# A change to a kernel

A Trainium2 kernel in Tile for eight cores. Each change is traced through the code before it is run; then its result is given, and at the end why.

## The kernel

This version passes the check below.

~~~python
import ml_dtypes
import numpy as np
import concourse.bass as bass
import concourse.tile as tile
from concourse import mybir
from contextlib import ExitStack
F32 = mybir.dt.float32
BF = mybir.dt.bfloat16
I32 = mybir.dt.int32
I16 = mybir.dt.int16
ALU = mybir.AluOpType
ACT = mybir.ActivationFunctionType
AX = mybir.AxisListType
NEG = -1.0e30
K0 = 10
def input_shard_spec():
    return {"x": (("core_a", "core_b", "hbm"), None, None)}
def bc(ap, n):
    return ap.unsqueeze(len(ap.shape)).broadcast_to(list(ap.shape) + [n])
def bmid(ap, n):
    return ap.unsqueeze(1).broadcast_to([ap.shape[0], n, ap.shape[1]])
def kernel(tc, ins, outs):
    nc = tc.nc
    V, S, G, T, D = nc.vector, nc.scalar, nc.gpsimd, nc.tensor, nc.sync
    out = outs[0]
    with ExitStack() as es:
        cp = es.enter_context(tc.sbuf_pool(name="const", bufs=1))
        wp = es.enter_context(tc.sbuf_pool(name="work", bufs=1))
        w2 = es.enter_context(tc.sbuf_pool(name="work2", bufs=2))
        xin = cp.tile([128, 8, 64], BF, name="xin")
        D.dma_start(out=xin[:], in_=ins["x"].rearrange("b (p t) f -> p (b t) f", t=8))
        eye = np.eye(128)
        rows = np.arange(128)
        g2r, br, tr = rows // 64, rows // 8 % 8, rows % 8
        cst = np.concatenate(
            [eye, np.triu(np.ones((128, 128)), 1)]
            + [eye * 2**t for t in range(8)]
            + [((br == B) * 1.0)[:, None] * (g2r[:, None] == g2r) * (tr[:, None] == tr) for B in range(8)],
            axis=1,
        ).astype(ml_dtypes.bfloat16)
        c1 = nc.inline_tensor(np.ascontiguousarray(cst[:, :256]), name="c1")
        c2 = nc.inline_tensor(np.ascontiguousarray(cst[:, 256:]), name="c2")
        con = cp.tile([128, 256], BF, name="con")
        S.dma_start(out=con[:], in_=c1[:, :])
        idb = con[:, 0:128]
        trib = con[:, 128:256]
        con2 = cp.tile([128, 2, 8, 128], BF, name="con2")
        idp = con2[:, 0]
        sel = con2[:, 1]
        Hn = cp.tile([128, 8, 64], BF, name="Hn")
        S.dma_start(out=Hn[:], in_=ins["L0_gnn_H"].rearrange("(p t) e -> p t e", t=8))
        adjn = cp.tile([128, 8, 1024], BF, name="adjn", tag="adjn")
        adjv = ins["adj"].rearrange("(p t) m -> p t m", t=8)
        for q in range(2):
            D.dma_start(out=adjn[q * 64 : (q + 1) * 64], in_=adjv[q * 64 : (q + 1) * 64])
        w0 = cp.tile([64, 64], BF, name="w0")
        S.dma_start(out=w0[:], in_=ins["L0_gnn_W"][:, :])
        wcat = cp.tile([64, 130], BF, name="wcat")
        S.dma_start(out=wcat[:, 66:130], in_=ins["L0_gnn_W_ind"][:, :])
        avec = cp.tile([64, 3], BF, name="avec")
        for i, k in enumerate(["L0_gnn_a_node", "L0_gnn_a_gn", "L0_gnn_a_ge"]):
            S.dma_start(out=avec[:, i : i + 1], in_=ins[k].rearrange("(p o) -> p o", o=1))
        fcW = cp.tile([64, 128], BF, name="fcW")
        D.dma_start(out=fcW[:], in_=ins["L0_gnn_fcW"][:, :])
        fcbb = cp.tile([128, 2], BF, name="fcbb")
        D.dma_start(out=fcbb[:, 0:1], in_=ins["L0_gnn_fcb"].rearrange("(p o) -> p o", o=1))
        D.dma_start(out=fcbb[:, 1:2], in_=ins["L0_gnn_av"].rearrange("(p o) -> p o", o=1))
        D.dma_start(out=con2[:].rearrange("p a b c -> p (a b c)"), in_=c2[:, :])
        w1 = cp.tile([64, 64], BF, name="w1")
        D.dma_start(out=w1[:], in_=ins["L1_gnn_W"][:, :])
        a1 = cp.tile([64, 2], BF, name="a1")
        for i in range(2):
            D.dma_start(out=a1[:, i : i + 1], in_=ins["L1_gnn_a"][i * 64 : (i + 1) * 64].rearrange("(p o) -> p o", o=1))
        w2g = cp.tile([64, 2, 64], BF, name="w2g")
        D.dma_start(out=w2g[:], in_=ins["L2_gnn_net_params"].rearrange("(l f g) -> f l g", l=2, f=64))
        wpad = cp.tile([128, 2, 8, 128], BF, name="wpad")
        wo = cp.tile([128, 8, 64], BF, name="wo")
        bh8 = cp.tile([8, 128], BF, name="bh8")
        bo1 = cp.tile([1, 64], BF, name="bo1")
        G.memset(wpad[0:64, 1], 0.0)
        G.memset(wpad[64:128, 0], 0.0)
        for g2 in range(2):
            D.dma_start(out=wpad[g2 * 64 : (g2 + 1) * 64, g2], in_=ins["L3_gnn_Wh"].rearrange("h c d -> c h d"))
        D.dma_start(out=wo[:], in_=ins["L3_gnn_W_out"].rearrange("(h d) c -> d h c", h=8))
        D.dma_start(out=bh8[:], in_=ins["L3_gnn_bh"][:, :])
        D.dma_start(out=bo1[:], in_=ins["L3_gnn_b_out"].rearrange("(o c) -> o c", o=1))
        onesb = cp.tile([128, 128], BF, name="onesb")
        G.memset(onesb[:], 1.0)
        onesf = cp.tile([1, 128], F32, name="onesf")
        G.memset(onesf[:], 1.0)
        idf = cp.tile([128, 128], F32, name="idf")
        V.tensor_copy(out=idf[:], in_=idb)
        X = cp.tile([128, 8, 64], F32, name="X")
        adjn_v = adjn[:].rearrange("p t (m s) -> p t s m", s=8)
        adjT = cp.tile([128, 8, 1024], BF, name="adjT")
        def layernorm(src, relu_nat=False):
            st = w2.tile([128, 8, 6], F32, name="ln_st", tag="ln_st")
            for t in range(8):
                V.bn_stats(out=st[:, t, :], in_=src[:, t, :])
            dd = w2.tile([128, 8], F32, name="ln_d", tag="ln_d")
            V.tensor_tensor(out=dd[:], in0=st[:, :, 1], in1=st[:, :, 4], op=ALU.subtract)
            vv = w2.tile([128, 8], F32, name="ln_v", tag="ln_v")
            V.tensor_tensor(out=vv[:], in0=st[:, :, 2], in1=st[:, :, 5], op=ALU.add)
            mn = w2.tile([128, 8], F32, name="ln_m", tag="ln_m")
            V.tensor_tensor(out=mn[:], in0=st[:, :, 1], in1=st[:, :, 4], op=ALU.add)
            V.scalar_tensor_tensor(out=dd[:], in0=dd[:], scalar=16.0, in1=dd[:], op0=ALU.mult, op1=ALU.mult)
            V.tensor_scalar(out=mn[:], in0=mn[:], scalar1=0.5, scalar2=None, op0=ALU.mult)
            xc = wp.tile([128, 8, 64], F32, name="ln_x", tag="s2b")
            G.tensor_tensor(out=xc[:], in0=src[:], in1=bc(mn[:], 64), op=ALU.subtract)
            V.tensor_tensor(out=vv[:], in0=vv[:], in1=dd[:], op=ALU.add)
            V.tensor_scalar(out=vv[:], in0=vv[:], scalar1=1.0 / 64, scalar2=1e-5, op0=ALU.mult, op1=ALU.add)
            y = w2.tile([128, 8], F32, name="ln_y", tag="ln_y")
            V.tensor_scalar(out=y[:].bitcast(I32), in0=vv[:].bitcast(I32), scalar1=-0.5, scalar2=float(0x5F3759DF), op0=ALU.mult, op1=ALU.add)
            u = w2.tile([128, 8], F32, name="ln_u", tag="ln_u")
            for _ in range(2):
                V.tensor_tensor(out=u[:], in0=y[:], in1=y[:], op=ALU.mult)
                V.scalar_tensor_tensor(out=u[:], in0=u[:], scalar=-0.5, in1=vv[:], op0=ALU.mult, op1=ALU.mult)
                V.scalar_tensor_tensor(out=y[:], in0=u[:], scalar=1.5, in1=y[:], op0=ALU.add, op1=ALU.mult)
            h = w2.tile([128, 8, 64], BF, name="ln_h", tag="ln_h")
            V.tensor_tensor(out=h[:], in0=xc[:], in1=bc(y[:], 64), op=ALU.mult)
            return h
        def transp(ps, src, name, relu):
            o = w2.tile([64, 1024], BF, name=name, tag="hT")
            for hf in range(2):
                for t in range(hf * 4, hf * 4 + 4):
                    T.transpose(ps[:, t * 128 : (t + 1) * 128], src[:, t, :], idb)
                sl = slice(hf * 512, hf * 512 + 512)
                if hf == 0:
                    S.activation(out=o[:, sl], in_=ps[:, sl], func=ACT.Relu if relu else ACT.Copy)
                elif relu:
                    V.tensor_scalar(out=o[:, sl], in0=ps[:, sl], scalar1=0.0, scalar2=None, op0=ALU.max)
                else:
                    V.tensor_copy(out=o[:, sl], in_=ps[:, sl])
            return o
        esA = ExitStack()
        pa = esA.enter_context(tc.psum_pool(name="pa", bufs=1))
        pb = esA.enter_context(tc.psum_pool(name="pb", bufs=3))
        pg = esA.enter_context(tc.psum_pool(name="pg", bufs=1))
        pt = esA.enter_context(tc.psum_pool(name="pt", bufs=1))
        pq = esA.enter_context(tc.psum_pool(name="pq", bufs=1))
        def psA(shape, dt=F32):
            return pa.tile(shape, dt, name="psa", tag="a")
        def psB(shape, dt=F32):
            return pb.tile(shape, dt, name="psb", tag="b")
        def psG(shape, dt=F32):
            return pg.tile(shape, dt, name="psg", tag="g")
        def psT(shape, dt=F32):
            return pt.tile(shape, dt, name="pst", tag="t")
        def psQ(shape, dt=F32):
            return pq.tile(shape, dt, name="psq_", tag="q")
        def adjT_tile(tm):
            ps = psT([128, 8, 128], BF)
            for t in range(8):
                T.transpose(ps[:, t, :], adjn_v[:, t, tm, :], idb)
            S.copy(out=adjT[:, tm, :].rearrange("p (t n) -> p t n", t=8), in_=ps[:])
        h = layernorm(xin)
        hT = transp(psB([64, 1024], BF), h, "hT0", True)
        mk = cp.tile([128, 8, 64], BF, name="mk")
        V.tensor_scalar(out=mk[:], in0=Hn[:], scalar1=0.0, scalar2=None, op0=ALU.is_gt)
        ps = psB([64, 1024], BF)
        for t in range(8):
            T.transpose(ps[:, t * 128 : (t + 1) * 128], mk[:, t, :], idb)
        mT = cp.tile([64, 1024], BF, name="mT")
        S.copy(out=mT[:], in_=ps[:])
        ps = psB([64, 64], BF)
        T.transpose(ps[:], w0[:], idb[:64, :64])
        w0T = cp.tile([64, 64], BF, name="w0T")
        V.tensor_copy(out=w0T[:], in_=ps[:])
        ps = psB([64, 4])
        T.matmul(ps[:, 0:2], lhsT=w0T[:], rhs=avec[:, 0:2], start=True, stop=True)
        V.tensor_copy(out=wcat[:, 0:64], in_=w0[:])
        V.tensor_copy(out=wcat[:, 64:65], in_=ps[:, 1:2])
        V.tensor_copy(out=wcat[:, 65:66], in_=ps[:, 0:1])
        ps = psA([64, 1024])
        for c in range(2):
            T.matmul(ps[:, c * 512 : (c + 1) * 512], lhsT=trib[0:64, 0:64], rhs=mT[:, c * 512 : (c + 1) * 512], start=True, stop=True)
        rk = cp.tile([64, 1024], BF, name="rk")
        V.scalar_tensor_tensor(out=rk[:], in0=ps[:], scalar=1.0, in1=mT[:], op0=ALU.add, op1=ALU.mult)
        oh = cp.tile([128, K0, 1024], BF, name="oh", tag="p20")[0:64]
        for k in range(K0):
            V.tensor_scalar(out=oh[:, k, :], in0=rk[:], scalar1=float(k + 1), scalar2=None, op0=ALU.is_equal)
        hW = cp.tile([128, 8, 65], BF, name="hW")
        hwi = cp.tile([128, 8, 65], BF, name="hwi")
        G.memset(hW[:, :, 64:65], 1.0)
        G.memset(hwi[:, :, 64:65], 1.0)
        hWf = wp.tile([128, 64, 8], BF, name="hWf")
        gs = cp.tile([128, 8, 2], F32, name="gs")
        for tq in range(3):
            n = 3 if tq < 2 else 2
            ps = psB([128, 3, 130])
            for i in range(n):
                t = tq * 3 + i
                T.matmul(ps[:, i, :], lhsT=hT[:, t * 128 : (t + 1) * 128], rhs=wcat[:], start=True, stop=True)
            V.tensor_copy(out=gs[:, tq * 3 : tq * 3 + n, :], in_=ps[:, :n, 64:66])
            V.tensor_copy(out=hW[:, tq * 3 : tq * 3 + n, 0:64], in_=ps[:, :n, 0:64])
            S.copy(out=hwi[:, tq * 3 : tq * 3 + n, 0:64], in_=ps[:, :n, 66:130])
            S.copy(out=hWf[:, :, tq * 3 : tq * 3 + n].rearrange("p f t -> p t f"), in_=ps[:, :n, 0:64])
        def gmax(col, name):
            m1 = wp.tile([128, 1], F32, name=name + "1")
            V.reduce_max(out=m1[:], in_=col, axis=AX.X)
            ps = psB([1, 128])
            T.transpose(ps[:], m1[:], idf[:])
            m2 = wp.tile([1, 1], F32, name=name + "2")
            V.reduce_max(out=m2[:], in_=ps[:], axis=AX.X)
            ps = psB([128, 1])
            T.matmul(ps[:], lhsT=onesf[:], rhs=m2[:], start=True, stop=True)
            m3 = wp.tile([128, 1], F32, name=name + "3")
            V.tensor_scalar(out=m3[:], in0=ps[:], scalar1=-1.0, scalar2=None, op0=ALU.mult)
            return m3
        sn = wp.tile([128, 8], F32, name="sn")
        V.scalar_tensor_tensor(out=sn[:], in0=gs[:, :, 1], scalar=0.2, in1=gs[:, :, 1], op0=ALU.mult, op1=ALU.max)
        c0 = gmax(sn[:], "c0")
        wn = wp.tile([128, 8], F32, name="wn")
        S.activation(out=wn[:], in_=sn[:], func=ACT.Exp, bias=c0[:])
        mw = wp.tile([128, 8, 64], BF, name="mw")
        V.tensor_tensor(out=mw[:], in0=mk[:], in1=bc(wn[:], 64), op=ALU.mult)
        ps = psB([64, 65])
        for t in range(8):
            T.matmul(ps[:], lhsT=mw[:, t, :], rhs=hW[:, t, :], start=(t == 0), stop=(t == 7))
        D0 = wp.tile([64, 2], F32, name="D0")
        V.tensor_copy(out=D0[:, 0:1], in_=ps[:, 64:65])
        V.reciprocal(out=D0[:, 1:2], in_=ps[:, 64:65])
        ha = wp.tile([64, 2, 64], F32, name="ha")
        agg = ha[:, 1, :]
        V.tensor_scalar(out=agg, in0=ps[:, 0:64], scalar1=D0[:, 1:2], scalar2=None, op0=ALU.mult)
        aggx = cp.tile([64, 64], BF, name="aggx")
        S.copy(out=aggx[:], in_=agg)
        he = wp.tile([64, 64], F32, name="he")
        S.activation(out=he[:], in_=agg, func=ACT.Exp)
        V.tensor_scalar(out=he[:], in0=he[:], scalar1=1.0, scalar2=-1.0, op0=ALU.min, op1=ALU.add)
        V.tensor_tensor(out=ha[:, 0, :], in0=agg, in1=he[:], op=ALU.max)
        ps = psB([64, 2, 64])
        for i in range(2):
            T.transpose(ps[:, i, :], ha[:, i, :], idf[:64, :64])
        haT = wp.tile([64, 2, 64], BF, name="haT")
        V.tensor_copy(out=haT[:], in_=ps[:])
        fcb = cp.tile([128, 2], F32, name="fcb")
        V.tensor_copy(out=fcb[:], in_=fcbb[:])
        ps = psB([128, 64])
        T.matmul(ps[:], lhsT=fcW[:], rhs=haT[:, 0, :], start=True, stop=True)
        th = wp.tile([128, 64], BF, name="th")
        S.activation(out=th[:], in_=ps[:], func=ACT.Tanh, bias=fcb[:, 0:1])
        ps = psB([64, 2])
        T.matmul(ps[:, 1:2], lhsT=haT[:, 1, :], rhs=avec[:, 2:3], start=True, stop=True)
        T.matmul(ps[:, 0:1], lhsT=th[:], rhs=fcbb[:, 1:2], start=True, stop=True)
        scx = wp.tile([64, 5], BF, name="scx")
        G.memset(scx[:, 4:5], 1.0)
        V.tensor_copy(out=scx[:, 0:2], in_=ps[:])
        V.tensor_tensor(out=scx[:, 2:4], in0=ps[:], in1=scx[:, 0:2], op=ALU.subtract)
        psS = psB([128, 8, K0, 5])
        for t in range(8):
            for k in range(K0):
                T.matmul(psS[:, t, k, :], lhsT=oh[:, k, t * 128 : (t + 1) * 128], rhs=scx[:], start=True, stop=True)
        sc = wp.tile([128, 8, K0, 5], F32, name="sc")
        V.tensor_copy(out=sc[:], in_=psS[:])
        lo = wp.tile([128, 8, K0, 2], F32, name="lo")
        V.tensor_tensor(out=lo[:], in0=sc[:, :, :, 0:2], in1=sc[:, :, :, 2:4], op=ALU.add)
        be = wp.tile([128, 8, K0], F32, name="be")
        V.tensor_tensor(out=be[:], in0=lo[:, :, :, 1], in1=bc(gs[:, :, 0], K0), op=ALU.add)
        S.activation(out=be[:], in_=be[:], func=ACT.Tanh, scale=0.5)
        lgt = wp.tile([128, 8, K0], F32, name="lgt")
        V.tensor_scalar(out=lgt[:], in0=sc[:, :, :, 4], scalar1=1.0e9, scalar2=-1.0e9, op0=ALU.mult, op1=ALU.add)
        V.tensor_tensor(out=lgt[:], in0=lgt[:], in1=lo[:, :, :, 0], op=ALU.add)
        m8 = wp.tile([128, 8], F32, name="m8")
        V.reduce_max(out=m8[:], in_=lgt[:], axis=AX.X)
        V.tensor_tensor(out=lgt[:], in0=lgt[:], in1=bc(m8[:], K0), op=ALU.subtract)
        S.activation(out=lgt[:], in_=lgt[:], func=ACT.Exp)
        beb = wp.tile([128, K0, 8], BF, name="beb")
        V.tensor_scalar(out=beb[:].rearrange("p k t -> p t k"), in0=be[:], scalar1=0.5, scalar2=0.5, op0=ALU.mult, op1=ALU.add)
        V.reduce_sum(out=m8[:], in_=lgt[:], axis=AX.X)
        V.reciprocal(out=m8[:], in_=m8[:])
        cfb = wp.tile([128, K0, 8], BF, name="cfb")
        V.tensor_tensor(out=cfb[:].rearrange("p k t -> p t k"), in0=lgt[:], in1=bc(m8[:], K0), op=ALU.mult)
        psg = psG([128, 512])
        for k in range(K0):
            ps = psB([128, 8, 64])
            for t in range(8):
                T.matmul(ps[:, t, :], lhsT=oh[:, k, t * 128 : (t + 1) * 128], rhs=aggx[:], start=True, stop=True)
            ak = w2.tile([128, 64, 8], BF, name="ak", tag="kx")
            S.copy(out=ak[:].rearrange("p f t -> p t f"), in_=ps[:])
            z = w2.tile([128, 64, 8], BF, name="hz", tag="hpe")
            V.tensor_tensor(out=z[:], in0=hWf[:], in1=ak[:], op=ALU.subtract)
            V.tensor_tensor(out=z[:], in0=z[:], in1=bmid(beb[:, k, :], 64), op=ALU.mult)
            V.tensor_tensor(out=z[:], in0=z[:], in1=ak[:], op=ALU.add)
            ez = w2.tile([128, 64, 8], BF, name="hez", tag="hpT")
            S.activation(out=ez[:], in_=z[:], func=ACT.Exp)
            V.tensor_scalar(out=ez[:], in0=ez[:], scalar1=1.0, scalar2=-1.0, op0=ALU.min, op1=ALU.add)
            V.tensor_tensor(out=ez[:], in0=ez[:], in1=z[:], op=ALU.max)
            V.tensor_tensor(out=ez[:], in0=ez[:], in1=bmid(cfb[:, k, :], 64), op=ALU.mult)
            T.matmul(psg[:], lhsT=idb, rhs=ez[:].rearrange("p f t -> p (f t)"), start=(k == 0), stop=(k == K0 - 1))
        for tm in range(8):
            adjT_tile(tm)
        def adj_mul(rhs, ncol, evac, lt=adjT):
            for tq in range(2):
                ps = psB([128, 4, ncol])
                for i in range(4):
                    t = tq * 4 + i
                    for tm in range(8):
                        T.matmul(ps[:, i, :], lhsT=lt[:, tm, t * 128 : (t + 1) * 128], rhs=rhs[:, tm, :], start=(tm == 0), stop=(tm == 7))
                evac(ps, tq * 4, 4)
        pair = wp.tile([128, 2, 8, 64], BF, name="pair")
        dg = wp.tile([128, 8], F32, name="dg")
        def ev0(ps, t0, nt):
            V.tensor_scalar(out=dg[:, t0 : t0 + nt], in0=ps[:, :, 64], scalar1=1.0, scalar2=None, op0=ALU.max)
            V.reciprocal(out=dg[:, t0 : t0 + nt], in_=dg[:, t0 : t0 + nt])
            V.tensor_tensor(out=pair[:, 0, t0 : t0 + nt, :], in0=ps[:, :, 0:64], in1=bc(dg[:, t0 : t0 + nt], 64), op=ALU.mult)
        adj_mul(hwi, 65, ev0)
        s2 = wp.tile([128, 2, 8], F32, name="s2")
        thp = cp.tile([128, 4, 1024], BF, name="thp", tag="k8")
        def pair_score(i):
            pT = transp(psB([64, 1024], BF), pair[:, i], f"pT{i}", False)
            ps = psA([128, 1024])
            for c in range(2):
                T.matmul(ps[:, c * 512 : (c + 1) * 512], lhsT=fcW[:], rhs=pT[:, c * 512 : (c + 1) * 512], start=True, stop=True)
                S.activation(out=thp[:, i, c * 512 : (c + 1) * 512], in_=ps[:, c * 512 : (c + 1) * 512], func=ACT.Tanh, bias=fcb[:, 0:1])
            psS = psB([128, 8])
            for t in range(8):
                T.matmul(psS[:, t : t + 1], lhsT=thp[:, i, t * 128 : (t + 1) * 128], rhs=fcbb[:, 1:2], start=True, stop=True)
            V.tensor_copy(out=s2[:, i, :], in_=psS[:])
        pair_score(0)
        V.tensor_copy(out=pair[:, 1], in_=psg[:].rearrange("p (f t) -> p t f", t=8))
        pair_score(1)
        ci = wp.tile([128, 8], F32, name="ci")
        V.tensor_tensor(out=ci[:], in0=s2[:, 0, :], in1=s2[:, 1, :], op=ALU.subtract)
        S.activation(out=ci[:], in_=ci[:], func=ACT.Tanh, scale=0.5)
        V.tensor_tensor(out=X[:], in0=xin[:], in1=pair[:, 1], op=ALU.add)
        df = wp.tile([128, 8, 64], F32, name="df", tag="s2b")
        V.tensor_tensor(out=df[:], in0=pair[:, 0], in1=pair[:, 1], op=ALU.subtract)
        V.tensor_scalar(out=ci[:], in0=ci[:], scalar1=0.5, scalar2=0.5, op0=ALU.mult, op1=ALU.add)
        V.tensor_tensor(out=df[:], in0=df[:], in1=bc(ci[:], 64), op=ALU.mult)
        V.tensor_tensor(out=X[:], in0=X[:], in1=df[:], op=ALU.add)
        ps = psT([64, 2])
        T.matmul(ps[:], lhsT=w1[:], rhs=a1[:], start=True, stop=True)
        w1c = cp.tile([64, 66], BF, name="w1c")
        V.tensor_copy(out=w1c[:, 64:66], in_=ps[:])
        psw = psT([64, 64], BF)
        T.transpose(psw[:], w1[:], idb[:64, :64])
        V.tensor_copy(out=w1c[:, 0:64], in_=psw[:])
        h = layernorm(X)
        hT = transp(psB([64, 1024], BF), h, "hT1", True)
        whn = cp.tile([128, 8, 65], BF, name="whn")
        G.memset(whn[:, :, 64:65], 1.0)
        ev = cp.tile([128, 8, 2], F32, name="ev")
        for tq in range(2):
            ps = psB([128, 4, 66])
            for i in range(4):
                t = tq * 4 + i
                T.matmul(ps[:, i, :], lhsT=hT[:, t * 128 : (t + 1) * 128], rhs=w1c[:], start=True, stop=True)
            V.tensor_copy(out=ev[:, tq * 4 : tq * 4 + 4, :], in_=ps[:, :, 64:66])
            S.copy(out=whn[:, tq * 4 : tq * 4 + 4, 0:64], in_=ps[:, :, 0:64])
        nT = gmax(ev[:, :, 1], "c1")
        pT_ = wp.tile([128, 1], F32, name="pT_")
        V.tensor_scalar(out=pT_[:], in0=nT[:], scalar1=-1.0, scalar2=None, op0=ALU.mult)
        nT2 = wp.tile([128, 1], F32, name="nT2")
        V.tensor_scalar(out=nT2[:], in0=nT[:], scalar1=0.2, scalar2=None, op0=ALU.mult)
        Bj = wp.tile([128, 2, 8], F32, name="Bj")
        S.activation(out=Bj[:, 0, :], in_=ev[:, :, 1], func=ACT.Exp, bias=nT[:])
        S.activation(out=Bj[:, 1, :], in_=ev[:, :, 1], func=ACT.Exp, scale=0.2, bias=nT2[:])
        Ai = wp.tile([128, 2, 8], F32, name="Ai")
        V.tensor_scalar(out=Ai[:, 0, :], in0=ev[:, :, 0], scalar1=pT_[:], scalar2=0.0, op0=ALU.add, op1=ALU.min)
        V.tensor_scalar(out=Ai[:, 1, :], in0=ev[:, :, 0], scalar1=pT_[:], scalar2=0.0, op0=ALU.add, op1=ALU.max)
        Ab = wp.tile([128, 2, 8], BF, name="Ab")
        S.activation(out=Ab[:, 0, :], in_=Ai[:, 0, :], func=ACT.Exp, scale=0.8)
        S.activation(out=Ab[:, 1, :], in_=Ai[:, 1, :], func=ACT.Exp, scale=-0.8)
        Ar = cp.tile([128, 4, 1024], BF, name="Ar", tag="k8")
        for i in range(2):
            ps = psA([128, 1024])
            for t in range(8):
                T.matmul(ps[:, t * 128 : (t + 1) * 128], lhsT=Ab[:, i, t : t + 1].broadcast_to([128, 128]), rhs=idb, start=True, stop=True)
            if i == 0:
                S.copy(out=Ar[:, i, :], in_=ps[:])
            else:
                V.tensor_copy(out=Ar[:, i, :], in_=ps[:])
        Pm = cp.tile([128, K0, 1024], BF, name="Pm", tag="p20")
        for tm in range(8):
            u = w2.tile([128, 1024], BF, name="u1", tag="kx")
            S.activation(out=u[:], in_=Ar[:, 0, :], func=ACT.Copy, scale=Bj[:, 0, tm : tm + 1])
            u2 = w2.tile([128, 1024], BF, name="u2", tag="hpe")
            V.tensor_scalar(out=u2[:], in0=Ar[:, 1, :], scalar1=Bj[:, 1, tm : tm + 1], scalar2=None, op0=ALU.mult)
            V.tensor_tensor(out=u[:], in0=u[:], in1=u2[:], op=ALU.max)
            E = G if tm in (0, 2, 4) else V
            E.tensor_tensor(out=Pm[:, tm, :], in0=u[:], in1=adjT[:, tm, :], op=ALU.mult)
        o1 = wp.tile([128, 8, 64], F32, name="o1")
        ez1 = wp.tile([128, 8, 64], F32, name="ez1", tag="s2b")
        D1 = wp.tile([128, 8], F32, name="D1")
        def ev1(ps, t0, nt):
            tt = slice(t0, t0 + nt)
            V.tensor_copy(out=D1[:, tt], in_=ps[:, :, 64])
            V.reciprocal(out=dg[:, tt], in_=ps[:, :, 64])
            V.tensor_tensor(out=o1[:, tt, :], in0=ps[:, :, 0:64], in1=bc(dg[:, tt], 64), op=ALU.mult)
            S.activation(out=ez1[:, tt, :], in_=o1[:, tt, :], func=ACT.Exp)
            V.tensor_scalar(out=ez1[:, tt, :], in0=ez1[:, tt, :], scalar1=1.0, scalar2=-1.0, op0=ALU.min, op1=ALU.add)
            V.tensor_tensor(out=ez1[:, tt, :], in0=ez1[:, tt, :], in1=o1[:, tt, :], op=ALU.max)
            V.tensor_tensor(out=X[:, tt, :], in0=X[:, tt, :], in1=ez1[:, tt, :], op=ALU.add)
        adj_mul(whn, 65, ev1, Pm)
        h = layernorm(X)
        zT = transp(psB([64, 1024], BF), h, "hT2", True)
        for l in range(2):
            zw = w2.tile([128, 8, 64], BF, name="zw", tag="zw")
            ps = psB([128, 8, 64])
            for t in range(8):
                T.matmul(ps[:, t, :], lhsT=zT[:, t * 128 : (t + 1) * 128], rhs=w2g[:, l, :], start=True, stop=True)
            V.tensor_copy(out=zw[:, 0:4], in_=ps[:, 0:4])
            S.copy(out=zw[:, 4:8], in_=ps[:, 4:8])
            if l == 0:
                ps = psA([64, 1024])
                zT = w2.tile([64, 1024], BF, name="zT2", tag="hT")
                for c in range(2):
                    cs = slice(c * 512, (c + 1) * 512)
                    for tm in range(8):
                        T.matmul(ps[:, cs], lhsT=zw[:, tm, :], rhs=adjT[:, tm, cs], start=(tm == 0), stop=(tm == 7))
                    if c == 0:
                        S.activation(out=zT[:, cs], in_=ps[:, cs], func=ACT.Relu)
                    else:
                        V.tensor_scalar(out=zT[:, cs], in0=ps[:, cs], scalar1=0.0, scalar2=None, op0=ALU.max)
            else:
                def ev2(ps, t0, nt):
                    V.scalar_tensor_tensor(out=X[:, t0 : t0 + nt, :], in0=ps[:], scalar=0.0, in1=X[:, t0 : t0 + nt, :], op0=ALU.max, op1=ALU.add)
                adj_mul(zw, 64, ev2)
        pw = cp.tile([128, 8], I16, name="pw")
        for t in range(8):
            G.memset(pw[:, t : t + 1], 2**t)
        code = wp.tile([128, 1024], BF, name="code", tag="code")
        for jh in range(2):
            ps = psQ([128, 4, 128])
            for ji in range(4):
                for t in range(8):
                    T.matmul(ps[:, ji, :], lhsT=adjn_v[:, t, jh * 4 + ji, :], rhs=idp[:, t, :], start=(t == 0), stop=(t == 7))
            S.copy(out=code[:, jh * 512 : (jh + 1) * 512], in_=ps[:].rearrange("p a b -> p (a b)"))
        anyb = wp.tile([128, 1024], BF, name="anyb", tag="idp")
        V.tensor_scalar(out=anyb[:], in0=code[:], scalar1=1.0, scalar2=None, op0=ALU.min)
        rkk = wp.tile([128, 1024], BF, name="rkk", tag="rkk")
        for c in range(2):
            cs = slice(c * 512, (c + 1) * 512)
            ps = psQ([128, 512])
            T.matmul(ps[:], lhsT=trib, rhs=anyb[:, cs], start=True, stop=True)
            V.scalar_tensor_tensor(out=rkk[:, cs], in0=ps[:], scalar=1.0, in1=anyb[:, cs], op0=ALU.add, op1=ALU.mult)
        gat = cp.tile([128, 16, 1024], BF, name="gat")
        psc = psQ([128, 8, 16])
        for s in range(16):
            V.tensor_scalar(out=gat[:, s, :], in0=rkk[:], scalar1=float(s + 1), scalar2=None, op0=ALU.is_equal)
            CG = w2.tile([128, 1024], BF, name="CG", tag="CG")
            G.tensor_tensor(out=CG[:], in0=gat[:, s, :], in1=code[:], op=ALU.mult)
            for j in range(8):
                T.matmul(psc[:, j, s : s + 1], lhsT=CG[:, j * 128 : (j + 1) * 128], rhs=onesb[:, 0:1], start=True, stop=True)
        kc = wp.tile([128, 128], I16, name="kc")
        V.tensor_copy(out=kc[:], in_=psc[:].rearrange("p a b -> p (a b)"))
        kb = wp.tile([128, 8, 128], I16, name="kb", tag="code")
        V.tensor_tensor(out=kb[:], in0=bmid(kc[:], 8), in1=bc(pw[:], 128), op=ALU.bitwise_and)
        mkn = wp.tile([128, 8, 128], BF, name="mkn")
        V.tensor_scalar(out=mkn[:], in0=kb[:], scalar1=0.0, scalar2=NEG, op0=ALU.is_equal, op1=ALU.mult)
        mkd = nc.dram_tensor("mkd", [1024, 128], BF)
        D.dma_start(out=mkd[:, :].rearrange("(p t) k -> p t k", t=8), in_=mkn[:])
        MB = cp.tile([128, 8, 128], BF, name="MB")
        for g2 in range(2):
            for B in range(8):
                r0 = g2 * 512 + B * 64
                D.dma_start(out=MB[g2 * 64 + B * 8 : g2 * 64 + B * 8 + 8], in_=mkd[r0 : r0 + 64, :].rearrange("(i t) k -> t i k", t=8))
        negN = cp.tile([128, 8, 1024], BF, name="negN")
        for t in range(8):
            G.tensor_scalar(out=negN[:, t, :], in0=adjn[:, t, :], scalar1=-NEG, scalar2=NEG, op0=ALU.mult, op1=ALU.add)
        Gt = cp.tile([64, 8, 64], BF, name="Gt")
        Mp = cp.tile([128, 2, 8, 2, 64], BF, name="Mp")
        G.memset(Mp[0:64, 1], 0.0)
        G.memset(Mp[64:128, 0], 0.0)
        wT = wp.tile([128, 8, 128], BF, name="wT", tag="idp")
        for hd in range(8):
            ps = psQ([128, 128], BF)
            for g2 in range(2):
                T.transpose(ps[:, g2 * 64 : (g2 + 1) * 64], wpad[0:64, 0, hd, :], idb[:64, :64])
            V.tensor_copy(out=wT[:, hd, :], in_=ps[:])
        ps = psQ([64, 8, 64])
        for hd in range(8):
            T.matmul(ps[:, hd, :], lhsT=wT[:, hd, 0:64], rhs=wT[:, hd, 0:64], start=True, stop=True)
        V.tensor_copy(out=Gt[:], in_=ps[:])
        ps = psQ([128, 8, 64])
        for hd in range(8):
            T.matmul(ps[:, hd, :], lhsT=wT[:, hd, :], rhs=wo[:, hd, :], start=True, stop=True)
        for g2 in range(2):
            for r in range(2):
                V.tensor_scalar(out=Mp[g2 * 64 : (g2 + 1) * 64, g2, :, r, :], in0=ps[g2 * 64 : (g2 + 1) * 64], scalar1=0.01 / 0.99, scalar2=None, op0=ALU.mult)
        wo2 = cp.tile([128, 8, 2, 64], BF, name="wo2")
        for r in range(2):
            G.tensor_copy(out=wo2[:, :, r, :], in_=wo[:])
        bhf = cp.tile([128, 8], F32, name="bhf")
        bhb = cp.tile([128, 8], BF, name="bhb")
        ps = psQ([128, 8], BF)
        T.transpose(ps[:], bh8[:], idb[:8, :8])
        V.tensor_copy(out=bhf[:], in_=ps[:])
        V.tensor_copy(out=bhb[:], in_=ps[:])
        ps = psQ([64, 1])
        for hd in range(8):
            T.matmul(ps[:], lhsT=wo[:, hd, :], rhs=bhb[:, hd : hd + 1], start=(hd == 0), stop=(hd == 7))
        cbo = cp.tile([64, 1], F32, name="cbo")
        V.tensor_scalar(out=cbo[:], in0=ps[:], scalar1=0.01, scalar2=None, op0=ALU.mult)
        bof = cp.tile([128, 64], F32, name="bof")
        ps = psQ([128, 64])
        T.matmul(ps[:], lhsT=onesb[0:1, :], rhs=bo1[:], start=True, stop=True)
        V.tensor_copy(out=bof[:], in_=ps[:])
        kxn = [cp.tile([128, 8, 2, 65], BF, name=f"kxn{i}") for i in range(2)]
        for i in range(2):
            G.memset(kxn[i][:, :, :, 64:65], 1.0)
        esA.close()
        esB = ExitStack()
        pk = esB.enter_context(tc.psum_pool(name="pk", bufs=1))
        pS = esB.enter_context(tc.psum_pool(name="pS", bufs=2))
        pT = esB.enter_context(tc.psum_pool(name="pT", bufs=2))
        pU = esB.enter_context(tc.psum_pool(name="pU", bufs=2))
        qq = cp.tile([128, K0, 1024], BF, name="qq", tag="p20")
        qq = qq[:, 0:8].rearrange("p a b -> p (a b)")
        Qbd = qq.rearrange("p (q g h t) -> p q g h t", q=64, g=2, h=8)
        qz = qq.rearrange("p (q g r) -> p q g r", q=64, g=2)
        G.memset(qz[0:64, :, 1, :], 0.0)
        G.memset(qz[64:128, :, 0, :], 0.0)
        hn = layernorm(X)
        hT = transp(pT.tile([64, 1024], BF, name="psT", tag="t"), hn, "hT3", True)
        h = w2.tile([128, 8, 64], BF, name="h3", tag="h3")
        G.tensor_scalar(out=h[:], in0=hn[:], scalar1=0.0, scalar2=None, op0=ALU.max)
        hTv = hT[:].rearrange("p (t g q) -> p g t q", t=8, g=2)
        for hd in range(8):
            ps = pS.tile([128, 8, 64], F32, name="psq", tag="s")
            for g2 in range(2):
                T.matmul(ps[g2 * 64 : (g2 + 1) * 64], lhsT=Gt[:, hd, :], rhs=hTv[:, g2], start=True, stop=True)
            S.copy(out=Qbd[0:64, :, 0, hd, :], in_=ps[0:64].rearrange("p t q -> p q t"))
            V.tensor_copy(out=Qbd[64:128, :, 1, hd, :], in_=ps[64:128].rearrange("p t q -> p q t"))
        UT = cp.tile([128, 32, 2, 8, 8], BF, name="UT", tag="k8")
        gv = gat[:].rearrange("m s (j g q) -> m j g s q", j=8, g=2)
        rmx = cp.tile([128, 64], F32, name="rmx")
        for B in range(8):
            ps = pk.tile([128, 8, 16, 8], F32, name="psk", tag="k")
            for j in range(8):
                for g2 in range(2):
                    T.matmul(ps[g2 * 64 : (g2 + 1) * 64, j], lhsT=h[:, j, :], rhs=gv[:, j, g2, :, B * 8 : (B + 1) * 8], start=True, stop=True)
            kx = w2.tile([128, 8, 128], BF, name="kx", tag="kx")
            S.copy(out=kx[:], in_=ps[:].rearrange("p j s q -> p q (j s)"))
            psn = pT.tile([128, 8, 128], BF, name="psn", tag="t")
            for i in range(8):
                T.transpose(psn[:, i, :], kx[:, i, :], idb)
            kn = kxn[B % 2]
            V.tensor_copy(out=kn[:, :, :, 0:64], in_=psn[:].rearrange("p q (g f) -> p q g f", g=2))
            pe = w2.tile([128, 8, 128], BF, name="hpe", tag="hpe")
            for hf in range(2):
                ps = pS.tile([128, 4, 128], F32, name="pss", tag="s")
                T.matmul(ps[:], lhsT=sel[:, B], rhs=MB[:, hf * 4 : hf * 4 + 4, :], start=True, stop=False)
                for ii in range(4):
                    i = hf * 4 + ii
                    T.matmul(ps[:, ii, :], lhsT=Qbd[:, B * 8 + i].rearrange("p g h t -> p (g h t)"), rhs=kx[:, i, :], start=False, stop=(ii == 3))
                mxv = rmx[:, B * 8 + hf * 4 : B * 8 + hf * 4 + 4]
                V.reduce_max(out=mxv, in_=ps[:], axis=AX.X)
                sm = w2.tile([128, 4, 128], F32, name="hsm", tag="hsm")
                V.tensor_tensor(out=sm[:], in0=ps[:], in1=bc(mxv, 128), op=ALU.subtract)
                S.activation(out=pe[:, hf * 4 : hf * 4 + 4], in_=sm[:], func=ACT.Exp)
            psT_ = pT.tile([128, 8, 128], BF, name="pst", tag="t")
            for i in range(8):
                T.transpose(psT_[:, i, :], pe[:, i, :], idb)
            pTs = w2.tile([128, 8, 128], BF, name="hpT", tag="hpT")
            S.copy(out=pTs[:], in_=psT_[:])
            U = w2.tile([128, 8, 64], BF, name="U", tag="U")
            for hf in range(2):
                pso = pU.tile([128, 4, 65], F32, name="pso", tag="u")
                for ii in range(4):
                    i = hf * 4 + ii
                    for g2 in range(2):
                        T.matmul(pso[g2 * 64 : (g2 + 1) * 64, ii, :], lhsT=pTs[:, i, g2 * 64 : (g2 + 1) * 64], rhs=kn[:, i, g2, :], start=True, stop=True)
                rc = w2.tile([128, 4], F32, name="hrc", tag="hrc")
                V.reciprocal(out=rc[:], in_=pso[:, :, 64])
                V.tensor_tensor(out=U[:, hf * 4 : hf * 4 + 4, :], in0=pso[:, :, 0:64], in1=bc(rc[:], 64), op=ALU.mult)
            psu = pT.tile([128, 4, 128], BF, name="psu", tag="t")
            for i in range(4):
                T.transpose(psu[:, i, :], U[:, 2 * i : 2 * i + 2, :].rearrange("p a f -> p (a f)"), idb)
            V.tensor_copy(out=UT[:, B * 4 : B * 4 + 4].rearrange("p q g h t -> p q (g h t)"), in_=psu[:])
        esB.close()
        esC = ExitStack()
        pc = esC.enter_context(tc.psum_pool(name="pc", bufs=2))
        p2 = esC.enter_context(tc.psum_pool(name="p2", bufs=1))
        catT = cp.tile([128, 8, 1024], BF, name="catT", tag="adjn")
        ph2 = p2.tile([128, 2, 512], F32, name="ph2", tag="h2")
        for hd in range(8):
            ps = pc.tile([128, 2, 512], F32, name="psc", tag="c")
            for pp in range(2):
                T.matmul(ps[:, pp], lhsT=wpad[:, pp, hd, :], rhs=UT[:, :, :, hd, :], start=True, stop=True)
            if hd in (1, 3, 5):
                V.tensor_scalar(out=catT[:, hd, :], in0=ps[:].rearrange("p a b -> p (a b)"), scalar1=bhf[:, hd : hd + 1], scalar2=0.0, op0=ALU.add, op1=ALU.max)
            else:
                S.activation(out=catT[:, hd, :], in_=ps[:].rearrange("p a b -> p (a b)"), func=ACT.Relu, bias=bhf[:, hd : hd + 1])
            for pp in range(2):
                T.matmul(ph2[:, pp], lhsT=Mp[:, pp, hd].rearrange("p a c -> p (a c)"), rhs=UT[:, :, :, hd, :], start=(hd == 0), stop=False)
                T.matmul(ph2[:, pp], lhsT=wo2[:, hd].rearrange("p a c -> p (a c)"), rhs=catT[:, hd, pp * 512 : (pp + 1) * 512], start=False, stop=(hd == 7))
        h2T = cp.tile([64, 1024], BF, name="h2T")
        h2v = h2T[:].rearrange("c (t g q pp) -> c pp q g t", t=8, g=2, pp=2)
        S.activation(out=h2v[:, 0], in_=ph2[0:64, 0].rearrange("c (q g t) -> c q g t", q=32, g=2), func=ACT.Identity, scale=0.99, bias=cbo[:])
        V.tensor_scalar(out=h2v[:, 1], in0=ph2[0:64, 1].rearrange("c (q g t) -> c q g t", q=32, g=2), scalar1=0.99, scalar2=cbo[:], op0=ALU.mult, op1=ALU.add)
        esC.close()
        esD = ExitStack()
        pS = esD.enter_context(tc.psum_pool(name="pS2", bufs=2))
        pT = esD.enter_context(tc.psum_pool(name="pT2", bufs=2))
        pU = esD.enter_context(tc.psum_pool(name="pU2", bufs=2))
        h2 = cp.tile([128, 8, 65], BF, name="h2")
        G.memset(h2[:, :, 64:65], 1.0)
        ps = pU.tile([128, 8, 64], BF, name="psh", tag="u")
        for t in range(8):
            T.transpose(ps[:, t, :], h2T[:, t * 128 : (t + 1) * 128], idb[:64, :64])
        V.tensor_copy(out=h2[:, :, 0:64], in_=ps[:])
        negv = negN[:].rearrange("p t (m s) -> p t s m", s=8)
        mxo = cp.tile([128, 2, 8], F32, name="mxo")
        mine = cp.tile([128, 8, 64], BF, name="mine")
        for t in range(8):
            ps = pS.tile([128, 1024], F32, name="pso2", tag="s")
            for c in range(2):
                cs = slice(c * 512, (c + 1) * 512)
                T.matmul(ps[:, cs], lhsT=idb, rhs=negv[:, t, c * 4 : c * 4 + 4, :], start=True, stop=False)
                T.matmul(ps[:, cs], lhsT=h2T[:, t * 128 : (t + 1) * 128], rhs=h2T[:, cs], start=False, stop=True)
            V.reduce_max(out=mxo[:, 0, t : t + 1], in_=ps[:], axis=AX.X)
            V.tensor_scalar(out=mxo[:, 1, t : t + 1], in0=mxo[:, 0, t : t + 1], scalar1=-1.0, scalar2=None, op0=ALU.mult)
            pe = w2.tile([128, 8, 128], BF, name="ope", tag="hpe")
            S.activation(out=pe[:].rearrange("p a b -> p (a b)"), in_=ps[:], func=ACT.Exp, bias=mxo[:, 1, t : t + 1])
            psT_ = pT.tile([128, 8, 128], BF, name="pst2", tag="t")
            for tm in range(8):
                T.transpose(psT_[:, tm, :], pe[:, tm, :], idb)
            pTs = w2.tile([128, 8, 128], BF, name="opT", tag="hpT")
            if t in (1, 4, 6):
                S.copy(out=pTs[:], in_=psT_[:])
            else:
                V.tensor_copy(out=pTs[:], in_=psT_[:])
            pso = pU.tile([128, 65], F32, name="puo", tag="u")
            for tm in range(8):
                T.matmul(pso[:], lhsT=pTs[:, tm, :], rhs=h2[:, tm, :], start=(tm == 0), stop=(tm == 7))
            rc = w2.tile([128, 1], F32, name="orc", tag="orc")
            V.reciprocal(out=rc[:], in_=pso[:, 64:65])
            o3 = w2.tile([128, 64], F32, name="o3", tag="o3")
            V.scalar_tensor_tensor(out=o3[:], in0=pso[:, 0:64], scalar=rc[:], in1=bof[:], op0=ALU.mult, op1=ALU.add)
            o4 = w2.tile([128, 64], F32, name="o4", tag="o4")
            G.tensor_scalar(out=o4[:], in0=o3[:], scalar1=0.01, scalar2=None, op0=ALU.mult)
            V.tensor_tensor(out=o3[:], in0=o3[:], in1=o4[:], op=ALU.max)
            G.tensor_tensor(out=mine[:, t, :], in0=X[:, t, :], in1=o3[:], op=ALU.add)
        esD.close()
        every = cp.tile([128, 8, 512], BF, name="every", tag="adjn")
        with tc.collective(replica_groups=[list(range(8))], shared_outs=[every[:]], sems=1) as cc:
            (recv,) = cc.sems
            cc.remote_dma_broadcast_einops(every[:], mine[:].rearrange("p t f -> p (t f)"), remote_sem=recv, repeat="R p f -> S p R f")
            cc.wait_inc(recv, 16, acquire=[every[:]])
        D.dma_start(out=out[:, :, :].rearrange("b (p t) f -> p b (t f)", t=8), in_=every[:])
~~~

## The check

Each version is built for the chip and then run in the instruction-level simulator with its race detector on. The run must end, and the outputs must be finite and agree with the reference within bounds. A version can fail by a data race, a semaphore race, a deadlock, NaN or inf, wrong values, a read of memory that it has not written, or a refusal by the build. The simulator fills memory that was never written with NaN and refuses most reads of bytes that still belong to an earlier tile. Tile gives a tile its slot at its first write; tiles of one tag take their slots in the order in which the code first writes them, while other ready work may be reordered; a deadlock over slots is found when the kernel is built. The race detector takes semaphore waits and drains, with what follows from them, as order. Queue order serves between TensorE's matmuls and transposes, except in the row-tile case below; on another engine it does not order a compute instruction's write after an earlier compute instruction's read, whatever the distance. It also counts as data races, when nothing orders them, two engines on one PSUM bank and 32-partition quadrant, reads included; two matmuls from different row tiles of one tiling mode into one bank and quadrant; and two Pool instructions in which different Q7 cores both read or both write the same 16 partitions, the cores being counted from each operand's start partition. A wait on an engine's compute instruction covers its earlier compute instructions. Most reads of SBUF or PSUM bytes last written under another tensor's name are refused, padding included.

## Change 1, to the kernel above

~~~diff
--- before.py
+++ after.py
@@ -35,7 +35,8 @@
         cst = np.concatenate(
             [eye, np.triu(np.ones((128, 128)), 1)]
             + [eye * 2**t for t in range(8)]
-            + [((br == B) * 1.0)[:, None] * (g2r[:, None] == g2r) * (tr[:, None] == tr) for B in range(8)],
+            + [((br == B) * 1.0)[:, None] * (g2r[:, None] == g2r) * (tr[:, None] == tr) for B in range(8)]
+            + [(rows[:, None] // 16 == np.arange(8)[None, :]) * 1.0],
             axis=1,
         ).astype(ml_dtypes.bfloat16)
         c1 = nc.inline_tensor(np.ascontiguousarray(cst[:, :256]), name="c1")
@@ -44,9 +45,10 @@
         S.dma_start(out=con[:], in_=c1[:, :])
         idb = con[:, 0:128]
         trib = con[:, 128:256]
-        con2 = cp.tile([128, 2, 8, 128], BF, name="con2")
-        idp = con2[:, 0]
-        sel = con2[:, 1]
+        con2 = cp.tile([128, 2056], BF, name="con2")
+        jdiag = con2[:, 2048:2056]
+        idp = con2[:, 0:1024].rearrange("p (a b) -> p a b", a=8)
+        sel = con2[:, 1024:2048].rearrange("p (a b) -> p a b", a=8)
         Hn = cp.tile([128, 8, 64], BF, name="Hn")
         S.dma_start(out=Hn[:], in_=ins["L0_gnn_H"].rearrange("(p t) e -> p t e", t=8))
         adjn = cp.tile([128, 8, 1024], BF, name="adjn", tag="adjn")
@@ -65,7 +67,7 @@
         fcbb = cp.tile([128, 2], BF, name="fcbb")
         D.dma_start(out=fcbb[:, 0:1], in_=ins["L0_gnn_fcb"].rearrange("(p o) -> p o", o=1))
         D.dma_start(out=fcbb[:, 1:2], in_=ins["L0_gnn_av"].rearrange("(p o) -> p o", o=1))
-        D.dma_start(out=con2[:].rearrange("p a b c -> p (a b c)"), in_=c2[:, :])
+        D.dma_start(out=con2[:], in_=c2[:, :])
         w1 = cp.tile([64, 64], BF, name="w1")
         D.dma_start(out=w1[:], in_=ins["L1_gnn_W"][:, :])
         a1 = cp.tile([64, 2], BF, name="a1")
@@ -155,13 +157,6 @@
             S.copy(out=adjT[:, tm, :].rearrange("p (t n) -> p t n", t=8), in_=ps[:])
         h = layernorm(xin)
         hT = transp(psB([64, 1024], BF), h, "hT0", True)
-        mk = cp.tile([128, 8, 64], BF, name="mk")
-        V.tensor_scalar(out=mk[:], in0=Hn[:], scalar1=0.0, scalar2=None, op0=ALU.is_gt)
-        ps = psB([64, 1024], BF)
-        for t in range(8):
-            T.transpose(ps[:, t * 128 : (t + 1) * 128], mk[:, t, :], idb)
-        mT = cp.tile([64, 1024], BF, name="mT")
-        S.copy(out=mT[:], in_=ps[:])
         ps = psB([64, 64], BF)
         T.transpose(ps[:], w0[:], idb[:64, :64])
         w0T = cp.tile([64, 64], BF, name="w0T")
@@ -171,14 +166,6 @@
         V.tensor_copy(out=wcat[:, 0:64], in_=w0[:])
         V.tensor_copy(out=wcat[:, 64:65], in_=ps[:, 1:2])
         V.tensor_copy(out=wcat[:, 65:66], in_=ps[:, 0:1])
-        ps = psA([64, 1024])
-        for c in range(2):
-            T.matmul(ps[:, c * 512 : (c + 1) * 512], lhsT=trib[0:64, 0:64], rhs=mT[:, c * 512 : (c + 1) * 512], start=True, stop=True)
-        rk = cp.tile([64, 1024], BF, name="rk")
-        V.scalar_tensor_tensor(out=rk[:], in0=ps[:], scalar=1.0, in1=mT[:], op0=ALU.add, op1=ALU.mult)
-        oh = cp.tile([128, K0, 1024], BF, name="oh", tag="p20")[0:64]
-        for k in range(K0):
-            V.tensor_scalar(out=oh[:, k, :], in0=rk[:], scalar1=float(k + 1), scalar2=None, op0=ALU.is_equal)
         hW = cp.tile([128, 8, 65], BF, name="hW")
         hwi = cp.tile([128, 8, 65], BF, name="hwi")
         G.memset(hW[:, :, 64:65], 1.0)
@@ -195,6 +182,13 @@
             V.tensor_copy(out=hW[:, tq * 3 : tq * 3 + n, 0:64], in_=ps[:, :n, 0:64])
             S.copy(out=hwi[:, tq * 3 : tq * 3 + n, 0:64], in_=ps[:, :n, 66:130])
             S.copy(out=hWf[:, :, tq * 3 : tq * 3 + n].rearrange("p f t -> p t f"), in_=ps[:, :n, 0:64])
+        mk = cp.tile([128, 8, 64], BF, name="mk")
+        V.tensor_scalar(out=mk[:], in0=Hn[:], scalar1=0.0, scalar2=None, op0=ALU.is_gt)
+        ps = psB([64, 1024], BF)
+        for t in range(8):
+            T.transpose(ps[:, t * 128 : (t + 1) * 128], mk[:, t, :], idb)
+        mT = cp.tile([64, 1024], BF, name="mT")
+        S.copy(out=mT[:], in_=ps[:])
         def gmax(col, name):
             m1 = wp.tile([128, 1], F32, name=name + "1")
             V.reduce_max(out=m1[:], in_=col, axis=AX.X)
@@ -234,6 +228,14 @@
             T.transpose(ps[:, i, :], ha[:, i, :], idf[:64, :64])
         haT = wp.tile([64, 2, 64], BF, name="haT")
         V.tensor_copy(out=haT[:], in_=ps[:])
+        ps = psA([64, 1024])
+        for c in range(2):
+            T.matmul(ps[:, c * 512 : (c + 1) * 512], lhsT=trib[0:64, 0:64], rhs=mT[:, c * 512 : (c + 1) * 512], start=True, stop=True)
+        rk = cp.tile([64, 1024], BF, name="rk")
+        V.scalar_tensor_tensor(out=rk[:], in0=ps[:], scalar=1.0, in1=mT[:], op0=ALU.add, op1=ALU.mult)
+        oh = cp.tile([128, K0, 1024], BF, name="oh", tag="p20")[0:64]
+        for k in range(K0):
+            V.tensor_scalar(out=oh[:, k, :], in0=rk[:], scalar1=float(k + 1), scalar2=None, op0=ALU.is_equal)
         fcb = cp.tile([128, 2], F32, name="fcb")
         V.tensor_copy(out=fcb[:], in_=fcbb[:])
         ps = psB([128, 64])
@@ -243,34 +245,38 @@
         ps = psB([64, 2])
         T.matmul(ps[:, 1:2], lhsT=haT[:, 1, :], rhs=avec[:, 2:3], start=True, stop=True)
         T.matmul(ps[:, 0:1], lhsT=th[:], rhs=fcbb[:, 1:2], start=True, stop=True)
-        scx = wp.tile([64, 5], BF, name="scx")
-        G.memset(scx[:, 4:5], 1.0)
-        V.tensor_copy(out=scx[:, 0:2], in_=ps[:])
-        V.tensor_tensor(out=scx[:, 2:4], in0=ps[:], in1=scx[:, 0:2], op=ALU.subtract)
-        psS = psB([128, 8, K0, 5])
+        hx = wp.tile([64, 2], F32, name="hx")
+        V.tensor_copy(out=hx[:], in_=ps[:])
+        psr = psB([1, 64])
+        T.transpose(psr[:], hx[:, 0:1], idf[:64, :64])
+        mx1 = wp.tile([1, 1], F32, name="mx1")
+        V.reduce_max(out=mx1[:], in_=psr[:], axis=AX.X)
+        psr = psB([64, 1])
+        T.matmul(psr[:], lhsT=onesf[:, 0:64], rhs=mx1[:], start=True, stop=True)
+        nmx = wp.tile([64, 1], F32, name="nmx")
+        V.tensor_scalar(out=nmx[:], in0=psr[:], scalar1=-1.0, scalar2=None, op0=ALU.mult)
+        scx = wp.tile([64, 3], BF, name="scx")
+        S.activation(out=scx[:, 0:1], in_=hx[:, 0:1], func=ACT.Exp, bias=nmx[:])
+        V.tensor_copy(out=scx[:, 1:2], in_=hx[:, 1:2])
+        V.tensor_tensor(out=scx[:, 2:3], in0=hx[:, 1:2], in1=scx[:, 1:2], op=ALU.subtract)
+        psS = psB([128, 8, K0, 3])
         for t in range(8):
             for k in range(K0):
                 T.matmul(psS[:, t, k, :], lhsT=oh[:, k, t * 128 : (t + 1) * 128], rhs=scx[:], start=True, stop=True)
-        sc = wp.tile([128, 8, K0, 5], F32, name="sc")
+        sc = wp.tile([128, 8, K0, 3], F32, name="sc")
         V.tensor_copy(out=sc[:], in_=psS[:])
-        lo = wp.tile([128, 8, K0, 2], F32, name="lo")
-        V.tensor_tensor(out=lo[:], in0=sc[:, :, :, 0:2], in1=sc[:, :, :, 2:4], op=ALU.add)
         be = wp.tile([128, 8, K0], F32, name="be")
-        V.tensor_tensor(out=be[:], in0=lo[:, :, :, 1], in1=bc(gs[:, :, 0], K0), op=ALU.add)
+        V.tensor_tensor(out=be[:], in0=sc[:, :, :, 1], in1=bc(gs[:, :, 0], K0), op=ALU.add)
+        V.tensor_tensor(out=be[:], in0=be[:], in1=sc[:, :, :, 2], op=ALU.add)
         S.activation(out=be[:], in_=be[:], func=ACT.Tanh, scale=0.5)
-        lgt = wp.tile([128, 8, K0], F32, name="lgt")
-        V.tensor_scalar(out=lgt[:], in0=sc[:, :, :, 4], scalar1=1.0e9, scalar2=-1.0e9, op0=ALU.mult, op1=ALU.add)
-        V.tensor_tensor(out=lgt[:], in0=lgt[:], in1=lo[:, :, :, 0], op=ALU.add)
         m8 = wp.tile([128, 8], F32, name="m8")
-        V.reduce_max(out=m8[:], in_=lgt[:], axis=AX.X)
-        V.tensor_tensor(out=lgt[:], in0=lgt[:], in1=bc(m8[:], K0), op=ALU.subtract)
-        S.activation(out=lgt[:], in_=lgt[:], func=ACT.Exp)
+        V.reduce_sum(out=m8[:], in_=sc[:, :, :, 0], axis=AX.X)
         beb = wp.tile([128, K0, 8], BF, name="beb")
         V.tensor_scalar(out=beb[:].rearrange("p k t -> p t k"), in0=be[:], scalar1=0.5, scalar2=0.5, op0=ALU.mult, op1=ALU.add)
-        V.reduce_sum(out=m8[:], in_=lgt[:], axis=AX.X)
-        V.reciprocal(out=m8[:], in_=m8[:])
+        m8r = wp.tile([128, 8], F32, name="m8r")
+        V.reciprocal(out=m8r[:], in_=m8[:])
         cfb = wp.tile([128, K0, 8], BF, name="cfb")
-        V.tensor_tensor(out=cfb[:].rearrange("p k t -> p t k"), in0=lgt[:], in1=bc(m8[:], K0), op=ALU.mult)
+        V.tensor_tensor(out=cfb[:].rearrange("p k t -> p t k"), in0=sc[:, :, :, 0], in1=bc(m8r[:], K0), op=ALU.mult)
         psg = psG([128, 512])
         for k in range(K0):
             ps = psB([128, 8, 64])
@@ -286,8 +292,9 @@
             S.activation(out=ez[:], in_=z[:], func=ACT.Exp)
             V.tensor_scalar(out=ez[:], in0=ez[:], scalar1=1.0, scalar2=-1.0, op0=ALU.min, op1=ALU.add)
             V.tensor_tensor(out=ez[:], in0=ez[:], in1=z[:], op=ALU.max)
-            V.tensor_tensor(out=ez[:], in0=ez[:], in1=bmid(cfb[:, k, :], 64), op=ALU.mult)
-            T.matmul(psg[:], lhsT=idb, rhs=ez[:].rearrange("p f t -> p (f t)"), start=(k == 0), stop=(k == K0 - 1))
+            ec = w2.tile([128, 64, 8], BF, name="hec", tag="hec")
+            (V if k == K0 - 1 else G).tensor_tensor(out=ec[:], in0=ez[:], in1=bmid(cfb[:, k, :], 64), op=ALU.mult)
+            T.matmul(psg[:], lhsT=idb, rhs=ec[:].rearrange("p f t -> p (f t)"), start=(k == 0), stop=(k == K0 - 1))
         for tm in range(8):
             adjT_tile(tm)
         def adj_mul(rhs, ncol, evac, lt=adjT):
@@ -436,15 +443,21 @@
             T.matmul(ps[:], lhsT=trib, rhs=anyb[:, cs], start=True, stop=True)
             V.scalar_tensor_tensor(out=rkk[:, cs], in0=ps[:], scalar=1.0, in1=anyb[:, cs], op0=ALU.add, op1=ALU.mult)
         gat = cp.tile([128, 16, 1024], BF, name="gat")
-        psc = psQ([128, 8, 16])
         for s in range(16):
             V.tensor_scalar(out=gat[:, s, :], in0=rkk[:], scalar1=float(s + 1), scalar2=None, op0=ALU.is_equal)
-            CG = w2.tile([128, 1024], BF, name="CG", tag="CG")
-            G.tensor_tensor(out=CG[:], in0=gat[:, s, :], in1=code[:], op=ALU.mult)
-            for j in range(8):
-                T.matmul(psc[:, j, s : s + 1], lhsT=CG[:, j * 128 : (j + 1) * 128], rhs=onesb[:, 0:1], start=True, stop=True)
+        gkv = gat[:].rearrange("m s (j g) -> m g j s", j=8)
+        cdv = code[:].rearrange("m (j g) -> m g j", j=8)
+        wjm = wp.tile([128, 128, 8], BF, name="wjm", tag="idp")
+        for gh in range(2):
+            ps = psQ([128, 64, 8])
+            for gi in range(64):
+                T.matmul(ps[:, gi, :], lhsT=gkv[:, gh * 64 + gi], rhs=cdv[:, gh * 64 + gi], start=True, stop=True)
+            V.tensor_tensor(out=wjm[:, gh * 64 : gh * 64 + 64, :], in0=ps[:], in1=bmid(jdiag, 64), op=ALU.mult)
+        psc = psQ([128, 128])
+        for j in range(8):
+            T.matmul(psc[:], lhsT=wjm[:, :, j], rhs=idb, start=(j == 0), stop=(j == 7))
         kc = wp.tile([128, 128], I16, name="kc")
-        V.tensor_copy(out=kc[:], in_=psc[:].rearrange("p a b -> p (a b)"))
+        V.tensor_copy(out=kc[:], in_=psc[:])
         kb = wp.tile([128, 8, 128], I16, name="kb", tag="code")
         V.tensor_tensor(out=kb[:], in0=bmid(kc[:], 8), in1=bc(pw[:], 128), op=ALU.bitwise_and)
         mkn = wp.tile([128, 8, 128], BF, name="mkn")
~~~

### Trace

1. Hunks in order.
 - The constants gain an eight-column block, `rows // 16 == col`.
 - `con2` becomes [128, 2056]; `idp`, `sel` and `jdiag` are views of it. Its DMA loses a rearrange.
 - The `mk`/`mT` block moves below the `hT`/`wcat` loop, and the `rk`/`oh` block (PSUM tag "a", SBUF tag "p20") moves below `haT`.
 - The score path is new: `hx`, `mx1`, `nmx`, a three-column `scx`, `psS` of [128,8,10,3], and no `lo` or `lgt`; `m8r` is added.
 - The product with `cfb` goes into `ec` (tag "hec"), on Pool except for the last k.
 - The `CG` loop is replaced by `gkv`, `cdv`, `wjm` (tag "idp"), two PSUM tiles of tag "q" and a new `psc`.

2. Constants. `cst[:, 256:]` holds 8·128 + 8·128 + 8 = 2056 columns, which is the width of `con2`. `idp` is columns 0..1023 split a=8, so `idp[:, t, :]` is still `eye * 2**t`. `sel[:, B]` is column block 8+B, as before. `jdiag` is written by the same DMA, under the name `con2`, before any reader. All its values are 0 or 1.

3. Moved blocks. Is any name read before it is written? `mk` is read by `mw` after `gmax`, and its new place is before that. `mT` is read by the moved `rk`; `rk` feeds `oh`; `oh` is first read by the `psS` matmuls, all later in the code. Tag "p20" still goes `oh`, `Pm`, `qq`. Tag "a" now gets its first tile at `rk`, and its next in `pair_score`. Tag "b" has three slots, and each `ps` or `psr` is consumed by a following copy or reduction without needing a later "b" tile, so no cycle arises there. The first "b" tiles are `hT0`'s and the `w0` transpose's, neither dependent on a later one.

4. New score operands. `T.transpose(psr[:], hx[:, 0:1], idf[:64, :64])` takes [64,1] to [1,64], fp32 throughout, the form `gmax` uses. `reduce_max` gives [1,1]. The matmul with `lhsT=onesf[:, 0:64]` has K=1, M=64, N=1 and fills [64,1]. `nmx` is its negation, and `hx[:, 0:1] + nmx` is at most 0, so `Exp` lies in (0, 1]. All three columns of `scx` are written: column 0 by ScalarE, 1 and 2 by VectorE. The two inputs of the column 2 subtraction both start at partition 0. `psS` needs 8·10·3·4 = 960 bytes, inside one bank.

5. Does the softmax still agree? For t=0, k=0, `oh[:, 0, 0:128]` picks at most one edge per node, so `sc[..., 0]` is the bf16 exponential of that edge, or 0 for an empty slot. Before, an empty slot had a logit near -1e9 and exponential 0. The common factor exp(-max) cancels in `sc * m8r`. Rounding the exponential to bf16 costs about one rounding, the size of the one `cfb` already takes. Underflow would need an edge score some 87 below the largest, which the printed inputs do not exclude; the scores are sums of 128 tanh values times `L0_gnn_av`.

6. What if a node has no edge? Then `m8` = 0, its reciprocal is infinite and 0·inf is NaN. The old code gave a uniform 1/10 over ten slots with `ak` = 0, hence ELU of `beb * hWf`. A masked softmax over 64 edges would mix real `aggx` rows instead, and a masked product would give 0. The old result fits neither, so agreement of the old version points to inputs where every node has an edge. The input generator's body is left out; this remains an inference and the main data-dependent risk.

7. `be`. Previously (hi + lo) + gs; now (hi + gs) + lo in fp32. The difference is a rounding. The in-place add has identical input and output patterns.

8. The ten-trip loop. At k=0, Pool reads `ez` and `cfb`, all SBUF, and writes `ec` slot 0; k=1 uses slot 1; k=2 reuses slot 0 after matmul 0 has read it. At k=9 VectorE does the product. Pool operands all start at partition 0, so each Q7 core keeps its own 16 partitions. `ez` (tag "hpT") is released by the product, with Tile's dependency from Pool back to ScalarE. PSUM is not touched by Pool. The accumulation over `psg` keeps start at 0 and stop at 9.

9. Compaction. `gkv[:, g]` is [m, j, s] with steps 128 and 1024 elements, 128 stationary columns in order p = 16j + s. `cdv[:, g]` is [m, j'], eight columns. So `ps[p, g, j']` = Σ_m gat[m, s, 128j+g]·code[m, 128j'+g]. First trip gi=0 of gh=0 uses g=0; a middle one, gi=32 of gh=1, uses g=96; the last uses g=127. `jdiag[p, j']` is 1 only at j' = p // 16 = j, which keeps the wanted diagonal. Then `psc[g, p]` = Σ_j `wjm[p, g, j]`, the old `psc[g, j, s]` flattened.

10. Exactness. For a column and rank only one m matches, so every sum is one `code` value, at most 255, and exact in bf16. Masked entries are finite times 0. The eight-step accumulation adds one nonzero to seven zeros, so `kc` receives the same integers.

11. Legality. Is a two-dimensional free pattern allowed for `lhsT`? The Trainium skill's SBUF page states that an operand carries a start and 4-D step/count pairs, with partitions from dim 0, and a step limit of 16 bits; 1024 fits. Already `rhs=UT[:, :, :, hd, :]` feeds a flatter output, so element counts govern there; no printed line shows a multi-dimensional `lhsT`. This stays a small build risk.

12. PSUM and slots. `psQ([128, 64, 8])` is 2048 bytes, one bank. Each of the 64 matmuls starts its own disjoint columns and never accumulates later, so clearing the bits of the bank is harmless, as the PSUM page's rules put it. VectorE reads it after all 64; the next tile waits for that read. `psc` starts once, at j=0. Tag "idp" runs `anyb`, `wjm`, `wT`, each 2048 bytes; `anyb` is last read by `rkk`, and `wjm` by the `psc` matmuls before `wT`. `kb` takes the slot of `code` after the last `cdv` read, since it depends on `kc`. No circular need appears.

13. Space. "CG" frees 4096 bytes and "hec" takes 2048; `lo` and `lgt` go, `sc` shrinks, and the small tiles add little. The total falls.

14. Weighing. No race, no unwritten byte and no slot cycle was found. The riskiest new access is the strided `gkv` stationary read, closed in value by the `jdiag` mask and one-match ranks. What remains is a node without edges or a refusal of the `lhsT` shape, neither shown by the printed lines. The forecast is that the version will pass.

Verdict before the run: it passes the check (chance of passing: 82 in 100).

### Result

The version was refused by the build.

~~~text
AssertionError: matmul: the stationary operand (lhsT) lowers to [[16384, 128], [128, 8], [1024, 16]], which must be a [K, M] pattern with exactly one free dimension (got 3 dims including the partition dim); slice or rearrange lhsT so its free dims merge (the compiler back end: "RHS AP can only have one free dimension")
~~~

## Trying a fix

Step 11 raised the shape of `lhsT` as a risk, but judged that element counts govern. The message says that a stationary operand needs exactly one free dimension. `gkv[:, gh * 64 + gi]` has two: j with step 128 and count 8, then s with step 1024 and count 16. With j outside s they cannot merge. With s outside j they do: 1024·s + 128·j = 128·(8s + j), one step of 128 and count 128. That needs no copy of `gat`. The repair must also follow the new row order p = 8s + j in two places: the diagonal block becomes `rows % 8`, and the evacuation into `kc` restores 16j + s, the order of `kx`. `wjm[:, :, j]` already has one free dimension.

~~~diff
--- before.py
+++ after.py
@@ -37,5 +37,5 @@
             + [eye * 2**t for t in range(8)]
             + [((br == B) * 1.0)[:, None] * (g2r[:, None] == g2r) * (tr[:, None] == tr) for B in range(8)]
-            + [(rows[:, None] // 16 == np.arange(8)[None, :]) * 1.0],
+            + [(rows[:, None] % 8 == np.arange(8)[None, :]) * 1.0],
             axis=1,
         ).astype(ml_dtypes.bfloat16)
@@ -446,5 +446,5 @@
         for s in range(16):
             V.tensor_scalar(out=gat[:, s, :], in0=rkk[:], scalar1=float(s + 1), scalar2=None, op0=ALU.is_equal)
-        gkv = gat[:].rearrange("m s (j g) -> m g j s", j=8)
+        gkv = gat[:].rearrange("m s n -> m (s n)").rearrange("m (p g) -> m g p", g=128)
         cdv = code[:].rearrange("m (j g) -> m g j", j=8)
         wjm = wp.tile([128, 128, 8], BF, name="wjm", tag="idp")
@@ -458,5 +458,5 @@
             T.matmul(psc[:], lhsT=wjm[:, :, j], rhs=idb, start=(j == 0), stop=(j == 7))
         kc = wp.tile([128, 128], I16, name="kc")
-        V.tensor_copy(out=kc[:], in_=psc[:])
+        V.tensor_copy(out=kc[:].rearrange("p (j s) -> p j s", j=8), in_=psc[:].rearrange("p (s j) -> p j s", j=8))
         kb = wp.tile([128, 8, 128], I16, name="kb", tag="code")
         V.tensor_tensor(out=kb[:], in0=bmid(kc[:], 8), in1=bc(pw[:], 128), op=ALU.bitwise_and)
~~~

The flattened view gives each `lhsT` one free dimension of 128 elements, step 128. Row p = 8s + j keeps column j = p % 8, and the strided copy puts each count back at 16j + s, so `kc` holds the old integers. No tile, slot or byte is added. A mistake in the order would show as wrong values. What remains is what the build stop hid: a node without edges, or rounding in the new score path. Neither seems likely, so a pass is expected. Chance of passing: 87 in 100.

The patched version passed the check.

The run confirms that the stationary view builds and the values agree; the patched version was not run on a chip. The patch cures the fault and keeps the whole change, with no order added. No hunk was tested alone. "The repair must also follow the new row order p = 8s + j in two places" is too strong for the second: the copy into `kx` could write its columns in the order 8s + j, with s and j kept as separate dims on both sides because they do not merge in the PSUM tile, and then `kc` would need no reordering.

## Why change 1 failed

The rule comes from the build's own message: partitions plus one free dimension for the stationary operand. Two free dims, each of count above 1 as here, merge only when the outer step equals the inner step times the inner count. Before the change `lhsT=CG[:, j * 128 : (j + 1) * 128]` was a contiguous slice with one free dimension, so that matmul kept the rule.

On a chip. The build refuses this version, so no program exists and nothing reaches a chip.

The trace in hindsight. Step 11 failed. It asked the right question, then leaned on the SBUF page's 4-D operand encoding and on `rhs=UT[:, :, :, hd, :]`, a moving operand, which says nothing of the stationary one. It noted that no printed line shows a multi-dimensional `lhsT`, yet ranked this a small risk. The kernel pointed the other way: `lhsT=Qbd[:, B * 8 + i].rearrange("p g h t -> p (g h t)")` and `lhsT=Mp[:, pp, hd].rearrange("p a c -> p (a c)")` flatten the stationary operand, while `rhs=UT[...]` is left unflattened.

Step 9 already had both steps in hand; it did not ask whether they merge. Its values under the old row order were sound, and step 14 called the strided `gkv` read closed "in value", which did not answer legality. The inference of step 6, that every node has an edge, agrees with the pass of the patched version.

To carry over. When a change feeds a rearranged view to a matmul as `lhsT`, write its free steps and counts and check that they merge into one dimension; a multi-dimensional `rhs` in the same kernel is no evidence for the stationary side. If the dims merge only in another order, follow the new row order through every mask and reader.
